# A change to a kernel

A Trainium2 kernel in Tile for eight cores. Each change is traced through the code before it is run; then its result is given, and at the end why.

## The inputs

From the reference program:

~~~python
kernel_name = 'mk_hybrid_d1_jaxref_r8_dc054c'
~~~

The reference program's inputs, by name, type and shape, before any split over the cores:

~~~text
L0_attn_a_x: bfloat16 [1, 2048, 128]
L0_attn_a_Wq: bfloat16 [128, 128]
L0_attn_a_Wk: bfloat16 [128, 128]
L0_attn_a_Wv: bfloat16 [128, 128]
L0_attn_a_Wo: bfloat16 [128, 128]
L0_attn_b_qkv_w: bfloat16 [128, 384]
L0_attn_b_qkv_b: bfloat16 [384]
L0_attn_b_out_w: bfloat16 [128, 128]
L0_attn_b_out_b: bfloat16 [128]
L0_ffn_ln1_g: bfloat16 [128]
L0_ffn_ln1_b: bfloat16 [128]
L0_ffn_Wqkv: bfloat16 [128, 384]
L0_ffn_bqkv: bfloat16 [384]
L0_ffn_Wo: bfloat16 [128, 128]
L0_ffn_bo: bfloat16 [128]
L0_ffn_ln2_g: bfloat16 [128]
L0_ffn_ln2_b: bfloat16 [128]
L0_ffn_gate_w: bfloat16 [128, 8]
L0_ffn_W1: bfloat16 [8, 128, 512]
L0_ffn_b1: bfloat16 [8, 512]
L0_ffn_W2: bfloat16 [8, 512, 128]
L0_ffn_b2: bfloat16 [8, 128]
L0_ffn_rW1: bfloat16 [128, 512]
L0_ffn_rb1: bfloat16 [512]
L0_ffn_rW2: bfloat16 [512, 128]
L0_ffn_rb2: bfloat16 [128]
L0_ffn_coef_w: bfloat16 [128, 2]
L0_ffn_coef_b: bfloat16 [2]
~~~

## The kernel

This version passes the check below. Parts that the changes do not touch are left out, as marked.

~~~python
import numpy as np
import concourse.bass as bass
import concourse.tile as tile
from concourse import mybir
from concourse.kernels.custom_comms.mesh import tile_mesh_allgather_device, tile_mesh_alltoall_device
F32 = mybir.dt.float32
F32R = mybir.dt.float32r
BF = mybir.dt.bfloat16
F16 = mybir.dt.float16
AF = mybir.ActivationFunctionType
ALU = mybir.AluOpType
AX = mybir.AxisListType
G8 = [list(range(8))]
SHIFT = 113.0
SCALE = float(1.0 / np.sqrt(8.0))
BIG = 3.0e38
VOFF = (0, 17, 51, 102)
def input_shard_spec():
    return {}
def _const_table():
    c = np.zeros((128, 512), np.float32)
    p = np.arange(128)
# ... lines 23 to 35 left out
def _rank_table():
    t = np.zeros((8, 128, 16), np.float32)
    for r in range(8):
        t[r, :, 0] = r
        t[r, :, 1:9] = (np.arange(8) < r).astype(np.float32)[None, :]
    return t
def kernel(tc, ins, outs):
    nc = tc.nc
    I = {k.replace("L0_", ""): v for k, v in ins.items()}
# ... lines 45 to 48 left out
    V = nc.vector
    P = nc.gpsimd
    A = nc.scalar
    class Pe:
        def __init__(self):
            self.us = 0.0
        def matmul(self, out, lhsT, rhs, **kw):
            cols = 1
            for n in rhs.shape[1:]:
                cols *= n
            f = 2.0 if lhsT.dtype == F32 else 0.25 if lhsT.shape[0] == 32 else 1.0
            self.us += max(0.03 * min(f, 1.0), cols * 0.00054 * f)
            return nc.tensor.matmul(out, lhsT=lhsT, rhs=rhs, **kw)
        def transpose(self, *a):
            self.us += 0.14
            return nc.tensor.transpose(*a)
    T = Pe()
    import contextlib
    es = contextlib.ExitStack()
    with es:
        cst = es.enter_context(tc.tile_pool(name="cst", bufs=1))
        wk = es.enter_context(tc.tile_pool(name="wk", bufs=2))
        pp = es.enter_context(tc.tile_pool(name="pp", bufs=4))
        psS = es.enter_context(tc.tile_pool(name="psS", bufs=3, space=bass.MemoryType.PSUM))
        psT = es.enter_context(tc.tile_pool(name="psT", bufs=1, space=bass.MemoryType.PSUM))
        psO = es.enter_context(tc.tile_pool(name="psO", bufs=1, space=bass.MemoryType.PSUM))
        class Flow:
            class At(float):
                pass
            def __init__(self):
                self.now = 0.0
                self.act = 0.0
                self.table = "exp"
                self.nS = 0
                self.free = [0.0] * 3
                self.freeT = 0.0
                self.urgent = lambda: False
                self.warm = False
                self.free3 = False
                self.items = []
                self.chains = []
                self.lock = None
                self.moe = False
            def actop(self, us, table="exp"):
                t = max(self.act, self.now + T.us + 0.2)
                if table != self.table:
                    t += 1.3
                    self.table = table
                self.act = t + us
                self.free[self.nS % 3] = self.act + 0.15
                return self.act
            def at(self, us):
                return Flow.At(self.now + T.us + us)
            def slots(self, n):
                return max(self.free[(self.nS + 1 + k) % 3] for k in range(n))
            def push(self, steps):
                for qk, pvs in steps:
                    box = []
                    pend = getattr(self, "pend", [])
                    self.items.append(["qk", lambda: self.slots(2), (lambda q=qk, b=box: b.extend(q()))])
                    self.items.extend(pend)
                    self.pend = [["pv", (lambda b=box, n=n: b[n][1] + 0.2), (lambda b=box, n=n, f=f: f(b[n][0]))]
                                 for n, f in enumerate(pvs)]
            def flush(self):
                self.items.extend(getattr(self, "pend", []))
                self.pend = []
            def start(self, gen, name="c", ready=0.0, gate=None, after=0):
                ch = {"name": name, "n": 0, "after": after, "gen": gen, "t": max(ready, self.now), "gate": gate, "done": False, "val": None}
                self.chains.append(ch)
                return ch
            @property
            def loose(self):
                return self.free3 or self.urgent()
            def spend(self):
                self.now += T.us
                T.us = 0.0
            def adv(self, ch):
                ch["n"] += 1
                if self.warm and self.loose:
                    self.idle(ch["t"] - self.now)
                self.now = max(self.now, ch["t"])
                with nc.named_scope(f'{ch["name"]}_{ch["n"]}'):
                    try:
# ... lines 132 to 138 left out
                if callable(r):
                    ch["gate"], r = r, 0.0
                ch["t"] = float(r) if isinstance(r, Flow.At) else self.now + (r or 0.0)
            def tick(self):
                live = [c for c in self.chains if c["gate"] is None or c["gate"]()]
                for c in live:
                    if c["gate"] is not None:
                        c["gate"] = None
                        c["t"] = max(c["t"], self.now + 0.9)
                head = self.items[0] if self.items else None
                if head and head[0] == "qk" and self.lock is not None:
                    head = None
                for c in live:
                    if not self.loose:
                        c["t"] = max(c["t"], self.freeT)
                best = min(live, key=lambda c: (max(c["t"], self.now), c["after"])) if live else None
                ready = head[1]() if head else None
                if head is None or best is None:
                    first = best is None
                elif self.urgent():
                    first = max(self.now, ready) + (0.45 if head[0] == "qk" else 1.1) <= best["t"] + 0.25
                else:
                    first = ready <= max(self.now, best["t"]) and (
                        best["t"] > self.now or (head[0] == "qk" and self.act < self.now + 0.5))
                if head and first:
                    self.now = max(self.now, ready)
                    self.items.pop(0)
                    head[2]()
# ... lines 167 to 171 left out
            def idle(self, gap):
                n = int(gap * 0.8 / 0.08)
                if n > 2:
                    s = S5(0.08 * n)
                    for _ in range(n):
                        T.matmul(s[:, 0:128], lhsT=zeros[:, 0:128], rhs=zeros[:, 0:128], start=True, stop=True)
            def drain(self, ch):
                while not ch["done"]:
                    self.tick()
                return ch["val"]
            def until(self, left=0):
                while len(self.items) > left:
                    self.tick()
        fl = Flow()
        def S():
            fl.nS += 1
            return psS.tile([128, 1024], F32, name="S", tag="S")
        def S5(us=0.9):
            end = fl.now + T.us + us
            if fl.loose and fl.slots(1) < fl.freeT:
                t = S()
                fl.free[fl.nS % 3] = end
                return t
            fl.freeT = end
            return psT.tile([128, 512], F32, name="T", tag="T")
        xx = cst.tile([128, 4, 128], BF, name="xx")
# ... lines 198 to 202 left out
        ct = cst.tile([128, 512], F32, name="ct")
        nc.scalar.dma_start(out=ct[:], in_=ctab[:, :])
        rt = cst.tile([128, 16], F32, name="rt")
        nc.sync.dma_start(out=rt[:], in_=rtab[bass.ds(pid, 1), :, :].rearrange("e p f -> (e p) f"))
        wla = cst.tile([128, 4, 128], BF, name="wla")
        for n in (1, 0, 2, 3):
            nc.scalar.dma_start(out=wla[:, n, :], in_=I["attn_a_W" + "qkvo"[n]][:, :])
        wqkv = cst.tile([128, 384], BF, name="wqkv")
        nc.sync.dma_start(out=wqkv[:], in_=I["ffn_Wqkv"][:, :])
        wof = cst.tile([128, 128], BF, name="wof")
        nc.sync.dma_start(out=wof[:], in_=I["ffn_Wo"][:, :])
        qkvw = cst.tile([128, 384], BF, name="qkvw")
        nc.sync.dma_start(out=qkvw[:], in_=I["attn_b_qkv_w"][:, :])
        outw = cst.tile([128, 128], BF, name="outw")
        nc.sync.dma_start(out=outw[:], in_=I["attn_b_out_w"][:, :])
        gw = cst.tile([128, 10], BF, name="gw")
        nc.sync.dma_start(out=gw[:, 0:8], in_=I["ffn_gate_w"][:, :])
        nc.sync.dma_start(out=gw[:, 8:10], in_=I["ffn_coef_w"][:, :])
        colb = cst.tile([128, 8], BF, name="colb")
        for n, k in enumerate(("ln1_g", "ln1_b", "ln2_g", "ln2_b")):
            nc.sync.dma_start(out=colb[:, n : n + 1], in_=I["ffn_" + k].rearrange("(p o) -> p o", o=1))
        nc.sync.dma_start(out=colb[:, 4:5], in_=I["ffn_bqkv"][256:384].rearrange("(p o) -> p o", o=1))
        brow = cst.tile([128, 1424], BF, name="brow")
        B1, B2, BO, BLIN, BOUT, BQ, BC = 0, 512, 640, 768, 1152, 1280, 1408
        w1 = cst.tile([128, 9, 512], BF, name="w1")
        w2 = cst.tile([128, 9, 4, 128], BF, name="w2")
        def load_biases():
            P.memset(brow[:], 0.0)
            P.memset(brow[0:2, BLIN : BLIN + 256], 1.0)
            for o in (0, 32):
                nc.sync.dma_start(out=brow[o : o + 8, B1 : B1 + 512], in_=I["ffn_b1"][:, :])
                nc.sync.dma_start(out=brow[o + 8 : o + 9, B1 : B1 + 512], in_=I["ffn_rb1"].rearrange("(o f) -> o f", o=1))
            nc.sync.dma_start(out=brow[0:8, B2 : B2 + 128], in_=I["ffn_b2"][:, :])
            nc.sync.dma_start(out=brow[8:9, B2 : B2 + 128], in_=I["ffn_rb2"].rearrange("(o f) -> o f", o=1))
            nc.sync.dma_start(out=brow[0:1, BO : BO + 128], in_=I["ffn_bo"].rearrange("(o f) -> o f", o=1))
            nc.sync.dma_start(out=brow[0:1, BLIN : BLIN + 384], in_=I["attn_b_qkv_b"].rearrange("(o f) -> o f", o=1))
            nc.sync.dma_start(out=brow[0:1, BOUT : BOUT + 128], in_=I["attn_b_out_b"].rearrange("(o f) -> o f", o=1))
            nc.sync.dma_start(out=brow[0:1, BQ : BQ + 128], in_=I["ffn_bqkv"][0:128].rearrange("(o f) -> o f", o=1))
            nc.sync.dma_start(out=brow[0:1, BC + 8 : BC + 10], in_=I["ffn_coef_b"].rearrange("(o f) -> o f", o=1))
        def load_experts(after):
            ld = []
            for e in range(0, 8, 2):
                ld.append(nc.sync.dma_start(out=w1[:, e : e + 2, :], in_=I["ffn_W1"][e : e + 2].rearrange("e d f -> d e f")))
                ld.append(nc.sync.dma_start(
                    out=w2[:, e : e + 2], in_=I["ffn_W2"][e : e + 2].rearrange("e (c p) d -> p e c d", p=128)))
            ld.append(nc.sync.dma_start(out=w1[:, 8, :], in_=I["ffn_rW1"][:, :]))
            ld.append(nc.sync.dma_start(out=w2[:, 8], in_=I["ffn_rW2"].rearrange("(c p) d -> p c d", p=128)))
            for d in ld:
                tc.add_manual_dep(d.ins, after.ins.name,
                                  mybir.DependencyInfo(mybir.DependencyClass.Sync, mybir.DependencyReason.DATA),
                                  reason="expert weights behind the first exchange")
        ident = ct[:, 0:128]
        sq, sk = ct[:, 128:129], ct[:, 129:130]
        hmask = ct[:, 146:162]
        nhalf = ct[:, 162:178]
        econ = ct[:, 178:188]
        mone = ct[:, 224:225]
        identb = cst.tile([128, 128], BF, name="identb")
        V.tensor_copy(identb[:], ident)
        zeros = cst.tile([128, 512], F16, name="zeros")
        V.memset(zeros[:], 0.0)
        ones = cst.tile([128, 128], F16, name="ones")
        V.memset(ones[:], 1.0)
        cmask = cst.tile([128, 16], F32, name="cmask")
        V.tensor_scalar(cmask[:], ct[:, 130:146], rt[:, 0:1], BIG, op0=ALU.is_le, op1=ALU.mult)
        lmask = ct[:, 256:384]
        ohe = cst.tile([128, 9, 128], F16, name="ohe")
        colf = cst.tile([128, 8], F32, name="colf")
        g1c, b1c, g2c, b2c = (colf[:, n : n + 1] for n in range(4))
        bvx = cst.tile([128, 128], BF, name="bvx")
        hmb = cst.tile([128, 4], BF, name="hmb")
        pmb = cst.tile([128, 8], BF, name="pmb")
        wpad = {}
        for nm in ("ka", "qa", "kf", "qf", "bq", "bqa", "bk"):
            t = cst.tile([128, 16, 32], BF, name="wp_" + nm)
            if nm in ("ka", "qa", "bqa", "bk"):
                V.memset(t[:], 0.0)
            wpad[nm] = t
        V.memset(wpad["bk"][0:1, :, 24:25], 1.0)
        V.memset(wpad["bqa"][0:1, :, 24:25], -SHIFT)
        def dup(dst, src, parts=128):
            V.tensor_copy(
                dst[:parts, :, 0:24].rearrange("p h (t d) -> p h t d", t=3),
                src.rearrange("p (h d) -> p h d", d=8).unsqueeze(2).to_broadcast([parts, 16, 3, 8]),
            )
        wvo = cst.tile([128, 256], BF, name="wvo")
        wva, woa = wvo[:, 0:128], wvo[:, 128:256]
        def turn(ns):
            sw = S5()
            for k, n in enumerate(ns):
                T.matmul(sw[:, 128 * k : 128 * k + 128], lhsT=wla[:, n, :], rhs=identb[:], start=True, stop=True)
            return sw
        wvf = wqkv[:, 256:384]
        def late_consts():
            for nm in ("kf", "qf", "bq"):
                P.memset(wpad[nm][:], 0.0)
            dup(wpad["kf"], wqkv[:, 128:256])
            dup(wpad["qf"], wqkv[:, 0:128])
            dup(wpad["bq"], brow[0:1, BQ : BQ + 128], 1)
            V.memset(wpad["bq"][0:1, :, 24:25], -SHIFT)
            V.tensor_copy(colf[:, 0:5], colb[:, 0:5])
            V.tensor_copy(bvx[:], colb[:, 4:5].to_broadcast([128, 128]))
            P.tensor_copy(ohe[:], ct[:, 229:238].unsqueeze(2).to_broadcast([128, 9, 128]))
            V.tensor_copy(hmb[:], ct[:, 225:229])
            V.tensor_copy(pmb[:], rt[:, 1:9])
        sets = []
        for n in range(3):
            k = cst.tile([128, 8, 4, 128], F16, name=f"K{n}")
            t = cst.tile([128, 8, 4, 170], F32R, name=f"V{n}")
            sets.append((k, t))
        def clear(n):
            t = sets[n][1][:].rearrange("p r g x -> p (r g) x")
            end = 0
            for i in range(4):
                f = VOFF[i] + 17 * i
                if f > end:
                    P.tensor_copy(t[:, :, end:f], zeros[:, 0:1].unsqueeze(2).to_broadcast([128, 32, f - end]))
                P.tensor_copy(t[:, :, f + 16 : f + 17], ones[:, 0:32].unsqueeze(2))
                end = f + 17
        def stats(x, n=1):
            mv = wk.tile([128, n, 2], F32, name="mv", tag=f"mv{n}")
            st = wk.tile([128, n, 6], F32, name="st", tag=f"st{n}")
            for k in range(n):
                V.bn_stats(st[:, k, :], x[:, k, :])
                V.bn_aggr(mv[:, k, :], st[:, k, :])
            return mv
        def rpow(mv, n, mul, add):
            v = wk.tile([128, n], F32, name="ve", tag=f"ve{n}")
            r = wk.tile([128, n], F32, name="rr", tag=f"rr{n}")
            V.tensor_scalar(v[:], mv[:, :, 1], mul, add, op0=ALU.mult, op1=ALU.add)
            fl.pow = P.tensor_tensor(r[:], v[:], nhalf[:, 0:n], op=ALU.pow)
            return r
        def norm(dst, x, mv, r, k=0):
            V.tensor_scalar(dst, x, mv[:, k, 0:1], r[:, k : k + 1], op0=ALU.subtract, op1=ALU.mult)
        def split(src, hi, lo, act=False):
            if act:
                A.copy(hi, src)
            else:
                V.tensor_copy(hi, src)
            V.tensor_tensor(lo, src, hi, op=ALU.subtract)
        def expand(dst, src, s):
            hi = wk.tile([128, 512], F16, name="hi", tag="exp")
            for c, p in zip((0, 256), src):
                if fl.loose:
                    A.copy(hi[:, c : c + 256], p)
                    fl.actop(0.4, fl.table)
                else:
                    V.tensor_copy(hi[:, c : c + 256], p)
            for c, p in zip((0, 256), src):
                V.scalar_tensor_tensor(dst[:, c : c + 256], hi[:, c : c + 256], s, p, op0=ALU.mult, op1=ALU.add)
        Qs = [cst.tile([128, 4, 128], F16, name=f"Q{n}") for n in range(2)]
        def padded(sh, w, bias):
            s = S5(2.6)
            halves = [s[:, 0:256], S5(2.6)[:, 0:256] if fl.loose else s[:, 256:512]]
            for g in range(4):
                o = halves[g // 2][:, 128 * (g % 2) : 128 * (g % 2) + 128]
                T.matmul(o, lhsT=w[:, 4 * g : 4 * g + 4, :], rhs=sh[:, 0, :], start=True, stop=False)
                T.matmul(o, lhsT=w[:, 4 * g : 4 * g + 4, :], rhs=sh[:, 1, :], start=False, stop=False)
                T.matmul(o, lhsT=bias[:, 4 * g : 4 * g + 4, :], rhs=ones[:], start=False, stop=True)
            return halves
        def qproj(Q, sh, w, bias):
            s = padded(sh, w, bias)
            expand(Q[:].rearrange("p g t -> p (g t)"), s, sq)
        def k_share(st, sh, wkp):
            s = padded(sh, wkp, wpad["bk"])
            kp = wk.tile([128, 512], F16, name="kp", tag="kp")
            expand(kp, s, sk)
            tile_mesh_allgather_device(
                tc, st[0][:].rearrange("p r g t -> p r (g t)"), kp[:], "R p f -> S p R f", replica_groups=G8)
        def v_share(sh, wv):
            s = S5()
            o = s[:, 0:128]
            T.matmul(o, lhsT=sh[:, 0, :], rhs=wv, start=True, stop=False)
            T.matmul(o, lhsT=sh[:, 1, :], rhs=wv, start=False, stop=True)
            vp = wk.tile([128, 16, 2, 8], F16, name="vp", tag="vp")
            split(o.rearrange("p (h d) -> p h d", d=8), vp[:, :, 0, :], vp[:, :, 1, :])
            vg = wk.tile([128, 8, 256], F16, name="vg", tag="vg")
            tile_mesh_allgather_device(
                tc, vg[:], vp[:].rearrange("p h t d -> p (h t d)"), "R p f -> S p R f", replica_groups=G8, stream="v")
            return vg
        def v_spread(st, vg):
            ins = None
            for i in range(4):
                f = VOFF[i] + 17 * i
                ins = V.tensor_copy(st[1][:, :, :, f : f + 16].rearrange("p r g x -> p (r g) x"),
                                    vg[:].rearrange("p r (g i x) -> p (r g) i x", g=4, i=4)[:, :, i, :])
            return ins
        class Out:
            def __init__(self):
                self.t = None
                self.sb = None
            def pv(self, Vt, kb, g, i, rhs, c0, c1):
                if self.t is None:
                    self.t = psO.tile([128, 512], F32, name="O", tag="O")
                    T.matmul(self.t[:68, :], lhsT=zeros[:, 0:68], rhs=zeros[:], start=True, stop=False, skip_group_check=True)
                T.matmul(
                    self.t[: 17 * (i + 1), 128 * g + c0 : 128 * g + c1],
                    lhsT=Vt[:, kb, g, VOFF[i] : VOFF[i] + 17 * (i + 1)],
                    rhs=rhs,
                    start=False,
                    stop=False,
                    skip_group_check=True,
                )
            def end(self):
                T.matmul(self.t[:68, 0:128], lhsT=zeros[:, 0:68], rhs=zeros[:, 0:128], start=False, stop=True, skip_group_check=True)
                self.sb = wk.tile([68, 512], F32, name="osb", tag="osb")
                V.tensor_copy(self.sb[:], self.t[:68, :])
        def step(Q, st, O, units, last, masked=()):
# ... lines 411 to 413 left out
            def qk():
# ... lines 415 to 425 left out
                for s in ss:
                    fl.nS += 1
                    pt = pp.tile([128, 1024], F32R, name="P", tag="P")
# ... lines 429 to 441 left out
            def pvs(n):
                def f(pt):
                    for b in range(2):
                        o = 512 * b
                        for (kb, c), w in zip(units, wide):
                            for g in range(4):
                                O.pv(Vt, kb, g, 2 * n + b, pt[:, o : o + w], c, 128)
                                o += w
                    if last and n == 1:
                        O.end()
                return f
            return qk, [pvs(0), pvs(1)]
        def seg(Q, st, O, last):
            return [step(Q, st, O, [(kb, 0)], last and kb == 7) for kb in range(8)]
        def causal(Q, st, O):
            return [step(Q, st, O, [(kb, 16 * kb) for kb in kbs], kbs[-1] == 7, kbs)
                    for kbs in ((0,), (1,), (2,), (3,), (4, 5), (6, 7))]
        def context(O):
# ... lines 460 to 464 left out
            rs = wk.tile([128, 4, 4], F32, name="rs", tag="rs")
            V.reciprocal(rs[:].rearrange("p g i -> p (g i)"), t[:, :, 16])
            guard(rs)
            c = wk.tile([128, 128], F32, name="ctx", tag="ctx")
# ... lines 469 to 474 left out
        good = cst.tile([128, 6, 16], F16, name="good")
        guards = []
        def guard(rs):
            if len(guards) == 6:
                return
            lo = wk.tile([128, 16], F32, name="glo", tag="glo")
            f = rs[:].rearrange("p g i -> p (g i)")
            P.tensor_scalar(lo[:], f, 1e-33, None, op0=ALU.is_ge)
            hi = wk.tile([128, 16], F32, name="ghi", tag="ghi")
            P.tensor_scalar(hi[:], f, 1e32, None, op0=ALU.is_le)
            P.tensor_tensor(good[:, len(guards), :], lo[:], hi[:], op=ALU.mult)
            guards.append(f)
        verdict = []
        def judge():
            s = S5()
            T.matmul(s[:, 0:96], lhsT=ones[:], rhs=good[:].rearrange("p n c -> p (n c)"), start=True, stop=True)
            n = cst.tile([128, 8], F32, name="gn")
            V.memset(n[:], 0.0)
            V.tensor_reduce(n[:, 0:1], s[:, 0:96], axis=AX.X, op=ALU.add)
            every = cst.tile([128, 8, 8], F32, name="gv")
            tile_mesh_allgather_device(tc, every[:], n[:], "R p f -> S p R f", replica_groups=G8, stream="v")
            m = cst.tile([1, 1], F32, name="gm")
            V.tensor_reduce(m[:], every[0:1, :, 0], axis=AX.X, op=ALU.min)
            bad = cst.tile([1, 1], mybir.dt.int32, name="bad")
            V.tensor_scalar(bad[:], m[:], 128.0 * 96.0 - 0.5, None, op0=ALU.is_lt)
            verdict.append(bad)
        def turned(c):
            s2 = S5()
            T.transpose(s2[:, 0:128], c[:], ident)
            ch = wk.tile([128, 2, 128], F16, name="ch", tag="ch")
            split(s2[:, 0:128], ch[:, 0, :], ch[:, 1, :])
            yield 0.95
            return ch
        def doubly(x):
            mv = stats(x[:].unsqueeze(1))
            r = rpow(mv, 1, 1.0 + 1e-5, 1e-10)
            z = wk.tile([128, 128], F32, name="z", tag="z")
            norm(z[:], x[:], mv, r)
            yield 2.5
            s = S5()
            T.transpose(s[:, 0:128], z[:], ident)
            xg = wk.tile([128, 128], F32, name="xg", tag="xg")
            V.tensor_scalar(xg[:], s[:, 0:128], g1c, b1c, op0=ALU.mult, op1=ALU.add)
            sh = wk.tile([128, 2, 128], F16, name="sh", tag="sh")
            split(xg[:], sh[:, 0, :], sh[:, 1, :])
            yield 1.0
            return sh
        def unorm(x):
            mv = stats(x[:].unsqueeze(1))
            r = rpow(mv, 1, 1.0, 1e-5)
            u = wk.tile([128, 128], F32, name="u", tag="u", bufs=4)
            norm(u[:], x[:], mv, r)
            return u
        def ffn_tail(O, xres, after=None, hold=False):
            u = unorm(xres)
            fl.warm = True
            ch = yield from context(O)
            s = S5()
            o = s[:, 0:128]
            T.matmul(o, lhsT=ch[:, 0, :], rhs=wof[:], start=True, stop=False)
            T.matmul(o, lhsT=ch[:, 1, :], rhs=wof[:], start=False, stop=False)
            T.matmul(o, lhsT=bvx[:], rhs=wof[:], start=False, stop=False)
            T.matmul(o, lhsT=ones[:], rhs=brow[:, BO : BO + 128], start=False, stop=True)
            h = wk.tile([128, 128], F32, name="h", tag="h")
            V.tensor_tensor(h[:], o, u[:], op=ALU.add)
            acc = wk.tile([128, 128], F32, name="acc", tag="acc")
            P.tensor_tensor(acc[:], h[:], xres[:], op=ALU.add)
            mv = stats(h[:].unsqueeze(1))
            r = rpow(mv, 1, 1.0, 1e-5)
            t = wk.tile([128, 128], F32, name="t", tag="t")
            norm(t[:], h[:], mv, r)
            yield 2.7
            s = S5()
            T.transpose(s[:, 0:128], t[:], ident)
            xt = wk.tile([128, 128], F32, name="xt", tag="xt")
            V.tensor_scalar(xt[:], s[:, 0:128], g2c, b2c, op0=ALU.mult, op1=ALU.add)
            xs = wk.tile([128, 2, 128], F16, name="xs", tag="xs")
            split(xt[:], xs[:, 0, :], xs[:, 1, :])
            yield 1.2
            s = S5()
            o = s[:, 0:10]
            T.matmul(o, lhsT=xs[:, 0, :], rhs=gw[:], start=True, stop=False)
            T.matmul(o, lhsT=xs[:, 1, :], rhs=gw[:], start=False, stop=False)
            T.matmul(o, lhsT=ones[:], rhs=brow[:, BC : BC + 10], start=False, stop=True)
            lg = wk.tile([128, 10], F32, name="lg", tag="lg")
            V.tensor_copy(lg[:], o)
            mx = wk.tile([128, 2], F32, name="mx", tag="mx")
            V.tensor_reduce(mx[:, 0:1], lg[:, 0:8], axis=AX.X, op=ALU.max)
            V.tensor_reduce(mx[:, 1:2], lg[:, 8:10], axis=AX.X, op=ALU.max)
            d = wk.tile([128, 10], F32, name="d", tag="d")
            V.tensor_scalar(d[:, 0:8], lg[:, 0:8], mx[:, 0:1], None, op0=ALU.subtract)
            V.tensor_scalar(d[:, 8:10], lg[:, 8:10], mx[:, 1:2], None, op0=ALU.subtract)
            ex = wk.tile([128, 10], F32, name="ex", tag="ex")
            P.tensor_tensor(ex[:], econ, d[:], op=ALU.pow)
            sm = wk.tile([128, 2], F32, name="sm", tag="sm")
            V.tensor_reduce(sm[:, 0:1], ex[:, 0:8], axis=AX.X, op=ALU.add)
            V.tensor_reduce(sm[:, 1:2], ex[:, 8:10], axis=AX.X, op=ALU.add)
            ri = wk.tile([128, 2], F32, name="ri", tag="ri")
            V.reciprocal(ri[:], sm[:])
            gc = wk.tile([128, 2], F32, name="gc", tag="gc")
            V.tensor_scalar(gc[:], ex[:, 8:10], ri[:, 1:2], None, op0=ALU.mult)
            V.tensor_tensor(gc[:, 0:1], gc[:, 0:1], ri[:, 0:1], op=ALU.mult)
            w = wk.tile([128, 8], F32, name="w", tag="w")
            V.tensor_scalar(w[:], lg[:, 0:8], mx[:, 0:1], gc[:, 0:1], op0=ALU.is_equal, op1=ALU.mult)
            if after is not None:
                after()
            if hold:
                yield lambda: not fl.items
            if fl.moe:
                yield lambda: not fl.moe
            fl.moe = True
            fl.warm = False
            he = wk.tile([128, 36, 128], F16, name="he", tag="he", bufs=1)
            hf = he[:].rearrange("p u t -> p (u t)")
            w1f = w1[:].rearrange("p e f -> p (e f)")
            def hidden(u0, n):
                s = S()
                for j in sorted(range(n), key=lambda j: (j % 4, j)):
                    e, c = divmod(u0 + j, 4)
                    r = slice(32 * (j // 4), 32 * (j // 4) + 32)
                    T.matmul(s[:, 128 * j : 128 * j + 128], lhsT=brow[r, B1 + 128 * c : B1 + 128 * c + 128], rhs=ohe[r, e, :],
                             start=j % 4 == 0, stop=False, skip_group_check=True)
                for j in range(n):
                    k = (u0 + j) * 128
                    T.matmul(s[:, 128 * j : 128 * j + 128], lhsT=w1f[:, k : k + 128], rhs=xs[:, 0, :], start=False, stop=True,
                             skip_group_check=True)
                A.activation(hf[:, u0 * 128 : (u0 + n) * 128], s[:, 0 : 128 * n], AF.Gelu)
                return fl.actop(0.05 + 128 * n * 0.000834, "gelu")
            def second(s, e0, n):
                for j in range(n):
                    e = e0 + j
                    o = s[:, 128 * j : 128 * j + 128]
                    for c in range(4):
                        T.matmul(o, lhsT=he[:, 4 * e + c, :], rhs=w2[:, e, c, :], start=c == 0, stop=False)
                    T.matmul(o, lhsT=ohe[:, e, :], rhs=brow[:, B2 : B2 + 128], start=False, stop=True)
                for j in range(n):
                    e = e0 + j
                    sc = w[:, e : e + 1] if e < 8 else gc[:, 1:2]
                    V.scalar_tensor_tensor(acc[:], s[:, 128 * j : 128 * j + 128], sc, acc[:], op0=ALU.mult, op1=ALU.add)
            fl.lock = he
            te = []
            for u0, n in ((32, 4), (0, 8), (8, 8), (16, 8), (24, 8)):
                te.append(hidden(u0, n))
                if u0 == 24:
                    fl.lock = None
                if 8 <= u0 < 32:
                    e, n = ((8, 1), (0, 2), (2, 2))[u0 // 8 - 1]
                    yield Flow.At(te[-3] + 0.2)
                    second(S5(), e, n)
                yield Flow.At(fl.slots(1))
            yield Flow.At(te[3] + 0.2)
            second(S5(), 4, 2)
            yield Flow.At(te[4] + 0.2)
            second(S5(), 6, 2)
            fl.moe = False
            yield 0.6
            return acc
        def attn1_tail(O, h, st):
            ch = yield from context(O)
            s = S5()
            o = s[:, 0:128]
            T.matmul(o, lhsT=ch[:, 0, :], rhs=woa, start=True, stop=False)
            T.matmul(o, lhsT=ch[:, 1, :], rhs=woa, start=False, stop=True)
            x1 = wk.tile([128, 128], F32, name="x1", tag="x1")
            V.tensor_tensor(x1[:], o, xo[:, h, :], op=ALU.add)
            sx = cst.tile([128, 8, 32], F32, name=f"sx{h}")
            gen = doubly(x1)
            yield next(gen)
            s = S5()
            T.transpose(s[:, 0:128], x1[:], ident)
            V.tensor_copy(sx[:, :, 0:16], s[:, 0:128].rearrange("p (s j) -> p s j", s=8))
            yield 0.0
            sh = yield from gen
            V.tensor_copy(sx[:, :, 16:32].bitcast(F16).rearrange("p s (t j) -> p s t j", t=2),
                          sh[:].rearrange("p t (s j) -> p s t j", s=8))
            rx = cst.tile([128, 8, 32], F32, name=f"rx{h}")
            tile_mesh_alltoall_device(tc, rx[:], sx[:], replica_groups=G8, stream="x")
            k_share(st, sh, wpad["kf"])
            ta, tk = fl.at(4.0), fl.at(6.0)
            yield 0.0
            vg = v_share(sh, wvf)
            qs = wk.tile([128, 2, 128], F16, name="qs", tag="qs")
            for t in range(2):
                V.tensor_copy(
                    qs[:, t, :].rearrange("p (j r) -> p j r", r=8),
                    rx[:, :, 16 + 8 * t : 24 + 8 * t].bitcast(F16).rearrange("p r j -> p j r"))
            rx2 = wk.tile([128, 16, 8], F32, name="rx2", tag="rx2")
            V.tensor_copy(rx2[:], rx[:, :, 0:16].rearrange("p r j -> p j r"))
            yield ta
            q = Qs[h]
            qproj(q, qs, wpad["qf"], wpad["bq"])
            yield 1.5
            s = S5()
            T.transpose(s[:, 0:128], rx2[:].rearrange("p j r -> p (j r)"), ident)
            x1o = cst.tile([128, 128], F32, name=f"x1o{h}")
            V.tensor_copy(x1o[:], s[:, 0:128])
            v_spread(st, vg)
            yield tk
            return q, x1o
        def linear_local(x, h):
            mv = stats(x[:].unsqueeze(1))
            r = rpow(mv, 1, 1.0, 1e-5)
            z = wk.tile([128, 128], F32, name="z", tag="z")
            norm(z[:], x[:], mv, r)
            yield 2.2
            s = S5()
            T.transpose(s[:, 0:128], z[:], ident)
            xh = wk.tile([128, 128], F16, name="xlh", tag="xlh")
# ... lines 683 to 685 left out
            for n in range(2):
                o = s[:, 128 * n : 128 * n + 128]
                T.matmul(o, lhsT=qkvw[:, 128 * n : 128 * n + 128], rhs=xh[:], start=True, stop=False)
                T.matmul(o, lhsT=brow[:, BLIN + 128 * n : BLIN + 128 * n + 128], rhs=ones[:], start=False, stop=True)
            t = s[:, 512:768]
            T.matmul(t, lhsT=xh[:], rhs=qkvw[:, 128:384], start=True, stop=False)
            T.matmul(t, lhsT=ones[:], rhs=brow[:, BLIN + 128 : BLIN + 384], start=False, stop=True)
            em = wk.tile([128, 384], F32, name="em", tag="em", bufs=1)
            A.activation(em[:, 256:384], t[:, 0:128], AF.Exp, bias=mone)
            A.activation(em[:, 0:256], s[:, 0:256], AF.Exp, bias=mone)
            te = fl.actop(0.6)
            fl.free[fl.nS % 3] = te + 1.2
            va = wk.tile([128, 16, 9], BF, name="va", tag="va")
            V.memset(va[:, :, 8:9], 1.0)
            V.tensor_copy(va[:, :, 0:8], t[:, 128:256].rearrange("p (h d) -> p h d", d=8))
            qk = wk.tile([128, 384], BF, name="qkl", tag="qkl")
            V.scalar_tensor_tensor(qk[:, 256:384], em[:, 256:384], 1.0, t[:, 0:128], op0=ALU.min, op1=ALU.max)
            V.scalar_tensor_tensor(qk[:, 0:256], em[:, 0:256], 1.0, s[:, 0:256], op0=ALU.min, op1=ALU.max)
            yield Flow.At(te + 0.6)
            s2 = S5()
            T.matmul(s2[:, 0:144], lhsT=qk[:, 256:384], rhs=va[:].rearrange("p h d -> p (h d)"), start=True, stop=True)
            cb = cst.tile([128, 16, 9], BF, name=f"cb{h}")
            V.tensor_tensor(cb[:], s2[:, 0:144].rearrange("p (h d) -> p h d", d=9),
                            hmask.unsqueeze(2).to_broadcast([128, 16, 9]), op=ALU.mult)
            gc = cst.tile([128, 8, 144], BF, name=f"gC{h}")
# ... lines 711 to 713 left out
            qx = wk.tile([128, 4, 128], BF, name="qx", tag="qx", bufs=1)
            at = wk.tile([128, 16, 128], BF, name="at", tag="vg")
# ... lines 716 to 729 left out
            qm = wk.tile([128, 8, 128], BF, name="qm", tag="qm", bufs=1)
# ... lines 731 to 733 left out
        def linear_tail(x, loc, box, h):
# ... lines 735 to 747 left out
            dn = wk.tile([128, 16], F32, name="dn", tag="dn")
            V.tensor_scalar(dn[:], sv[:, :, 8], 1e-6, None, op0=ALU.add)
            V.reciprocal(dn[:], dn[:])
            c = wk.tile([128, 128], F32, name="ctx", tag="ctx")
# ... lines 752 to 760 left out
            x3 = cst.tile([128, 128], F32, name=f"x3{h}")
# ... lines 762 to 777 left out
        def mid(O, x1o, h, box):
            x2 = yield from ffn_tail(O, x1o)
            loc = yield from linear_local(x2, h)
            box[h] = loc[3]
            return (yield from linear_tail(x2, loc, box, h))
        def spread(h, box):
            vg, tv = box[2 + h]
            yield tv
            v_spread(sets[KV2[h]], vg)
        def final(O, x3, h):
            y = yield from ffn_tail(O, x3, judge if h and not verdict else None, hold=not h)
            yb = cst.tile([128, 128], BF, name=f"yb{h}")
            V.tensor_copy(yb[:], y[:])
            yg = wk.tile([128, 8, 128], BF, name="yg", tag="vg")
            tile_mesh_allgather_device(tc, yg[:], yb[:], "R p f -> S p R f", replica_groups=G8, stream="x")
            nc.sync.dma_start(out=ov[h], in_=yg[:])
        def first_parts(n):
            mv, r = mvr[n // 2]
            z = wk.tile([128, 128], F32, name="z", tag="z")
            norm(z[:], xx[:, n, :], mv, r, n % 2)
            yield 0.0
            s = S5()
            T.transpose(s[:, 0:128], z[:], ident)
            qs = wk.tile([128, 2, 128], F16, name="qs", tag="qs")
            split(s[:, 0:128], qs[:, 0, :], qs[:, 1, :])
            yield 0.95
            return qs
        def keys_in(h):
            sh = yield from first_parts(h)
            k_share(sets[h], sh, wpad["ka"])
            tk = fl.at(5.2)
            yield 0.0
            vg = v_share(sh, wva)
            tv = fl.at(5.3)
            yield tk
            yield tv
            return v_spread(sets[h], vg)
        def queries_in(h):
            qs = yield from first_parts(2 + h)
            qproj(Qs[h], qs, wpad["qa"], wpad["bqa"])
        with tc.manual_schedule(engines={mybir.EngineType.PE, mybir.EngineType.Activation, mybir.EngineType.DVE}):
# ... lines 819 to 847 left out
            OA, OB = Out(), Out()
# ... lines 849 to 852 left out
        with tc.manual_schedule(engines={mybir.EngineType.PE, mybir.EngineType.Activation}):
# ... lines 854 to 860 left out
            fl.push(causal(Qs[1], sets[1], OB))
            b = fl.start(attn1_tail(OB, 1, sets[KV1[1]]), "f1B", gate=lambda: OB.sb is not None)
            fl.until(6)
            q0, x10 = fl.drain(a)
            FA, FB = Out(), Out()
# ... lines 866 to 870 left out
            box = {}
            a = fl.start(mid(FA, x10, 0, box), "mA", gate=lambda: FA.sb is not None)
            b = fl.start(mid(FB, x11, 1, box), "mB", gate=lambda: FB.sb is not None)
            fl.urgent = lambda: FB.sb is not None
            q0, x30 = fl.drain(a)
            v = fl.start(spread(0, box), "vA")
            fl.until()
            GA, GB = Out(), Out()
# ... lines 879 to 882 left out
            fl.free3 = False
            fl.urgent = lambda: False
            fl.push(seg(q0, sets[KV2[1]], GA, True))
            fl.push(seg(q1, sets[KV2[0]], GB, False) + seg(q1, sets[KV2[1]], GB, True))
            fl.flush()
            fl.drain(v)
            a = fl.start(final(GA, x30, 0), "lA", gate=lambda: GA.sb is not None, after=1)
            b = fl.start(final(GB, x31, 1), "lB", gate=lambda: GB.sb is not None)
            fl.until()
            fl.free3 = True
# ... lines 893 to 895 left out
        def summed(Q, parts):
            O = Out()
            for g in range(4):
                for i in range(4):
                    mx = wk.tile([128, 2], F32, name="smx", tag="smx")
                    sb = []
                    for n, (st, msk) in enumerate(parts):
# ... lines 903 to 906 left out
                        t = pp.tile([128, 1024], F32, name="P", tag="P")
                        if msk:
                            V.tensor_tensor(t[:], s[:], far[:], op=ALU.add)
                        else:
                            V.tensor_copy(t[:], s[:])
                        V.tensor_reduce(mx[:, n : n + 1], t[:], axis=AX.X, op=ALU.max)
                        sb.append(t)
                    sh = wk.tile([128, 1], F32, name="ssh", tag="ssh")
                    V.tensor_reduce(sh[:], mx[:, 0 : len(parts)], axis=AX.X, op=ALU.max)
                    for (st, _), t in zip(parts, sb):
                        V.tensor_scalar(t[:], t[:], sh[:], None, op0=ALU.subtract)
                        A.activation(t[:], t[:], AF.Exp, scale=SCALE)
                        for b in range(2):
                            s = S5()
                            for c in range(4):
                                T.transpose(s[:, 128 * c : 128 * c + 128], t[:, 512 * b + 128 * c : 512 * b + 128 * c + 128], ident)
                            pt = wk.tile([128, 512], F32R, name="pt", tag="vg")
                            V.tensor_copy(pt[:], s[:, 0:512])
                            for c in range(4):
                                O.pv(st[1], 4 * b + c, g, i, pt[:, 128 * c : 128 * c + 128], 0, 128)
            O.end()
            return O
        def alone(gen):
            while True:
                try:
                    next(gen)
                except StopIteration as e:
                    return e.value
        with tc.If(again == 1):
            far = wk.tile([128, 1024], F32, name="far", tag="he", bufs=1)
            P.iota(far[:], pattern=[[1, 1024]], base=0, channel_multiplier=-8, allow_small_or_imprecise_dtypes=True)
            V.tensor_scalar(far[:], far[:], rt[:, 0:1], -1e30, op0=ALU.is_gt, op1=ALU.mult)
            for h in range(2):
                alone(keys_in(h))
                alone(queries_in(h))
            OA = summed(Qs[0], [(sets[0], True)])
            OB = summed(Qs[1], [(sets[0], False), (sets[1], True)])
            q0, x10 = alone(attn1_tail(OA, 0, sets[KV1[0]]))
            q1, x11 = alone(attn1_tail(OB, 1, sets[KV1[1]]))
            parts = [(sets[n], False) for n in KV1]
            FA, FB = summed(q0, parts), summed(q1, parts)
            q0, x30 = alone(mid(FA, x10, 0, box))
            q1, x31 = alone(mid(FB, x11, 1, box))
            alone(spread(0, box))
            alone(spread(1, box))
            parts = [(sets[n], False) for n in KV2]
            GA, GB = summed(q0, parts), summed(q1, parts)
# ... lines 954 to 956 left out
~~~

## The check

Each version is built for the chip and then run in the instruction-level simulator with its race detector on. The run must end, and the outputs must be finite and agree with the reference within bounds. A version can fail by a data race, a semaphore race, a deadlock, NaN or inf, wrong values, a read of memory that it has not written, or a refusal by the build. The simulator fills memory that was never written with NaN and refuses most reads of bytes that still belong to an earlier tile. Tile gives a tile its slot at its first write; tiles of one tag take their slots in the order in which the code first writes them, while other ready work may be reordered; a deadlock over slots is found when the kernel is built.

## Change 1, to the kernel above

~~~diff
--- before.py
+++ after.py
@@ -88,7 +88,6 @@
                 self.items = []
                 self.chains = []
                 self.lock = None
-                self.moe = False
             def actop(self, us, table="exp"):
                 t = max(self.act, self.now + T.us + 0.2)
                 if table != self.table:
@@ -263,6 +262,8 @@
         V.memset(zeros[:], 0.0)
         ones = cst.tile([128, 128], F16, name="ones")
         V.memset(ones[:], 1.0)
+        order = cst.tile([128, 8], F32, name="order")
+        P.iota(order[:], pattern=[[-1, 8]], base=8, channel_multiplier=0, allow_small_or_imprecise_dtypes=True)
         cmask = cst.tile([128, 16], F32, name="cmask")
         V.tensor_scalar(cmask[:], ct[:, 130:146], rt[:, 0:1], BIG, op0=ALU.is_le, op1=ALU.mult)
         lmask = ct[:, 256:384]
@@ -551,6 +552,20 @@
             xs = wk.tile([128, 2, 128], F16, name="xs", tag="xs")
             split(xt[:], xs[:, 0, :], xs[:, 1, :])
             yield 1.2
+            he = wk.tile([128, 8, 128], F16, name="he", tag="he")
+            hf = he[:].rearrange("p u t -> p (u t)")
+            w1f = w1[:].rearrange("p e f -> p (e f)")
+            def shared(s):
+                for c in range(4):
+                    T.matmul(s[:, 128 * c : 128 * c + 128], lhsT=brow[0:32, B1 + 128 * c : B1 + 128 * c + 128], rhs=ohe[0:32, 8, :],
+                             start=c == 0, stop=False, skip_group_check=True)
+                for c in range(4):
+                    k = (32 + c) * 128
+                    T.matmul(s[:, 128 * c : 128 * c + 128], lhsT=w1f[:, k : k + 128], rhs=xs[:, 0, :], start=False, stop=True,
+                             skip_group_check=True)
+            def gelu(s, c0, c1):
+                A.activation(hf[:, c0:c1], s, AF.Gelu)
+                return fl.actop(0.05 + (c1 - c0) * 0.000834, "gelu")
             s = S5()
             o = s[:, 0:10]
             T.matmul(o, lhsT=xs[:, 0, :], rhs=gw[:], start=True, stop=False)
@@ -558,8 +573,41 @@
             T.matmul(o, lhsT=ones[:], rhs=brow[:, BC : BC + 10], start=False, stop=True)
             lg = wk.tile([128, 10], F32, name="lg", tag="lg")
             V.tensor_copy(lg[:], o)
-            mx = wk.tile([128, 2], F32, name="mx", tag="mx")
+            mx = wk.tile([128, 4], F32, name="mx", tag="mx")
             V.tensor_reduce(mx[:, 0:1], lg[:, 0:8], axis=AX.X, op=ALU.max)
+            tie = wk.tile([128, 8], F32, name="tie", tag="tie")
+            V.scalar_tensor_tensor(tie[:], lg[:, 0:8], mx[:, 0:1], order[:], op0=ALU.is_equal, op1=ALU.mult)
+            V.tensor_reduce(mx[:, 2:3], tie[:], axis=AX.X, op=ALU.max)
+            oh = wk.tile([128, 8], BF, name="oh", tag="oh")
+            V.tensor_scalar(oh[:], tie[:], mx[:, 2:3], None, op0=ALU.is_equal)
+            if after is not None:
+                after()
+            early = fl.loose and not hold
+            if early:
+                s1 = S5(1.2)
+                shared(s1)
+                gelu(s1[:, 0:512], 0, 512)
+            yield 1.0
+            xm = wk.tile([128, 8, 128], F16, name="xm", tag="xm")
+            oht = wk.tile([8, 128], BF, name="oht", tag="oht")
+            n = 2 if fl.loose else 1
+            for b in range(0, 2, n):
+                s = S() if n == 2 else S5()
+                for k in range(4 * n):
+                    e = 4 * b + k
+                    T.matmul(s[:, 128 * k : 128 * k + 128], lhsT=oh[:, e : e + 1].to_broadcast([128, 128]), rhs=identb[:],
+                             start=True, stop=True)
+                for k in range(0, 4 * n, 4):
+                    e = 4 * b + k
+                    V.tensor_tensor(xm[:, e : e + 4, :], s[:, 128 * k : 128 * k + 512].rearrange("p (e t) -> p e t", t=128),
+                                    xs[:, 0, :].unsqueeze(1).to_broadcast([128, 4, 128]), op=ALU.mult)
+                if n == 2:
+                    fl.free[fl.nS % 3] = fl.now + T.us + 1.5
+                else:
+                    yield 0.9
+            s = S5()
+            T.matmul(s[0:8, 0:128], lhsT=oh[:], rhs=identb[:], start=True, stop=True)
+            V.tensor_copy(oht[:], s[0:8, 0:128])
             V.tensor_reduce(mx[:, 1:2], lg[:, 8:10], axis=AX.X, op=ALU.max)
             d = wk.tile([128, 10], F32, name="d", tag="d")
             V.tensor_scalar(d[:, 0:8], lg[:, 0:8], mx[:, 0:1], None, op0=ALU.subtract)
@@ -575,58 +623,50 @@
             V.tensor_scalar(gc[:], ex[:, 8:10], ri[:, 1:2], None, op0=ALU.mult)
             V.tensor_tensor(gc[:, 0:1], gc[:, 0:1], ri[:, 0:1], op=ALU.mult)
             w = wk.tile([128, 8], F32, name="w", tag="w")
-            V.tensor_scalar(w[:], lg[:, 0:8], mx[:, 0:1], gc[:, 0:1], op0=ALU.is_equal, op1=ALU.mult)
-            if after is not None:
-                after()
+            V.tensor_scalar(w[:], oh[:], gc[:, 0:1], None, op0=ALU.mult)
+            yield 0.5
             if hold:
                 yield lambda: not fl.items
-            if fl.moe:
-                yield lambda: not fl.moe
-            fl.moe = True
             fl.warm = False
-            he = wk.tile([128, 36, 128], F16, name="he", tag="he", bufs=1)
-            hf = he[:].rearrange("p u t -> p (u t)")
-            w1f = w1[:].rearrange("p e f -> p (e f)")
-            def hidden(u0, n):
-                s = S()
-                for j in sorted(range(n), key=lambda j: (j % 4, j)):
-                    e, c = divmod(u0 + j, 4)
-                    r = slice(32 * (j // 4), 32 * (j // 4) + 32)
-                    T.matmul(s[:, 128 * j : 128 * j + 128], lhsT=brow[r, B1 + 128 * c : B1 + 128 * c + 128], rhs=ohe[r, e, :],
-                             start=j % 4 == 0, stop=False, skip_group_check=True)
-                for j in range(n):
-                    k = (u0 + j) * 128
-                    T.matmul(s[:, 128 * j : 128 * j + 128], lhsT=w1f[:, k : k + 128], rhs=xs[:, 0, :], start=False, stop=True,
+            def second(e0, n, sc):
+                s = S5(1.2)
+                h0 = 0 if e0 == 8 else 4
+                for c in range(4):
+                    T.matmul(s[:, 0 : 128 * n], lhsT=he[:, h0 + c, :], rhs=w2[:, e0 : e0 + n, c, :], start=c == 0,
+                             stop=c == 3 and e0 < 8, skip_group_check=True)
+                if e0 == 8:
+                    T.matmul(s[:, 0:128], lhsT=ohe[:, 8, :], rhs=brow[:, B2 : B2 + 128], start=False, stop=True,
                              skip_group_check=True)
-                A.activation(hf[:, u0 * 128 : (u0 + n) * 128], s[:, 0 : 128 * n], AF.Gelu)
-                return fl.actop(0.05 + 128 * n * 0.000834, "gelu")
-            def second(s, e0, n):
-                for j in range(n):
-                    e = e0 + j
-                    o = s[:, 128 * j : 128 * j + 128]
-                    for c in range(4):
-                        T.matmul(o, lhsT=he[:, 4 * e + c, :], rhs=w2[:, e, c, :], start=c == 0, stop=False)
-                    T.matmul(o, lhsT=ohe[:, e, :], rhs=brow[:, B2 : B2 + 128], start=False, stop=True)
-                for j in range(n):
-                    e = e0 + j
-                    sc = w[:, e : e + 1] if e < 8 else gc[:, 1:2]
-                    V.scalar_tensor_tensor(acc[:], s[:, 128 * j : 128 * j + 128], sc, acc[:], op0=ALU.mult, op1=ALU.add)
-            fl.lock = he
-            te = []
-            for u0, n in ((32, 4), (0, 8), (8, 8), (16, 8), (24, 8)):
-                te.append(hidden(u0, n))
-                if u0 == 24:
-                    fl.lock = None
-                if 8 <= u0 < 32:
-                    e, n = ((8, 1), (0, 2), (2, 2))[u0 // 8 - 1]
-                    yield Flow.At(te[-3] + 0.2)
-                    second(S5(), e, n)
+                    T.matmul(s[:, 128:256], lhsT=oht[:], rhs=brow[0:8, B2 : B2 + 128], start=True, stop=True,
+                             skip_group_check=True)
+                for j, c in enumerate(sc):
+                    V.scalar_tensor_tensor(acc[:], s[:, 128 * j : 128 * j + 128], c, acc[:], op0=ALU.mult, op1=ALU.add)
+            if not early:
                 yield Flow.At(fl.slots(1))
-            yield Flow.At(te[3] + 0.2)
-            second(S5(), 4, 2)
-            yield Flow.At(te[4] + 0.2)
-            second(S5(), 6, 2)
-            fl.moe = False
+            s = S5(2.8) if early else S()
+            if not early:
+                shared(s)
+            c1 = 0 if early else 512
+            for c in range(4):
+                T.matmul(s[:, c1 + 128 * c : c1 + 128 * c + 128], lhsT=brow[0:8, B1 + 128 * c : B1 + 128 * c + 128], rhs=oht[:],
+                         start=c == 0, stop=False, skip_group_check=True)
+            for e in range(8):
+                for c in range(4):
+                    k = (4 * e + c) * 128
+                    T.matmul(s[:, c1 + 128 * c : c1 + 128 * c + 128], lhsT=w1f[:, k : k + 128], rhs=xm[:, e, :], start=False,
+                             stop=e == 7, skip_group_check=True)
+            te = gelu(s[:, 0 : c1 + 512], 512 - c1, 1024)
+            if early:
+                second(8, 1, (gc[:, 1:2], gc[:, 0:1]))
+            yield Flow.At(te + 0.2)
+            second(0, 4, [w[:, e : e + 1] for e in range(0, 4)])
+            if not early:
+                yield 0.6
+                second(8, 1, (gc[:, 1:2], gc[:, 0:1]))
+            yield 0.0
+            second(4, 2, [w[:, e : e + 1] for e in range(4, 6)])
+            yield 0.0
+            second(6, 2, [w[:, e : e + 1] for e in range(6, 8)])
             yield 0.6
             return acc
         def attn1_tail(O, h, st):
@@ -933,7 +973,7 @@
                 except StopIteration as e:
                     return e.value
         with tc.If(again == 1):
-            far = wk.tile([128, 1024], F32, name="far", tag="he", bufs=1)
+            far = wk.tile([128, 1024], F32, name="far", tag="far", bufs=1)
             P.iota(far[:], pattern=[[1, 1024]], base=0, channel_multiplier=-8, allow_small_or_imprecise_dtypes=True)
             V.tensor_scalar(far[:], far[:], rt[:, 0:1], -1e30, op0=ALU.is_gt, op1=ALU.mult)
             for h in range(2):
~~~

### Trace

1. The diff, in order.
 - `self.moe` goes from `Flow`.
 - New `cst` tile `order` [128, 8] F32, written by `P.iota`.
 - `he` becomes [128, 8, 128] F16 under tag "he" without `bufs=1`, with helpers `shared` and `gelu`.
 - `mx` widens to 4 columns; new `tie`, `oh`; `after()` moves up; `early` is added.
 - New `xm` [128, 8, 128] F16 and `oht` [8, 128] BF, fed by PSUM tiles from `S()` or `S5()`.
 - `w` comes from `oh`; the `moe` gate and `fl.lock = he` go.
 - The expert loop is rewritten around one routed hidden block.
 - `far` gets its own tag "far".

2. Does `order` choose one expert? `base=8`, step -1 gives 8, 7, ..., 1. `tie` is that value where the logit equals `mx[:, 0:1]`, otherwise 0. `mx[:, 2:3]` is at least 1, so `oh` is one-hot on the first maximum. `mx[:, 2:3]` and `tie` are written just before they are read.

3. Is `xm` right? `lhsT=oh[:, e : e + 1].to_broadcast([128, 128])` with `identb` gives oh[t, e] in every output partition. Both operands are BF in SBUF, and the output is 128 fp32 columns. The vector multiply has one PSUM input and one SBUF input. With n = 2, e runs 0 to 7 in one S tile of two banks. With n = 1, b = 0 covers 0 to 3 and b = 1 covers 4 to 7. Each product is complete in its own columns, so a later `start=True` in the bank harms none.

4. Are the hidden columns consistent? Early: `s1` fills hf 0:512, then c1 = 0 and `gelu(s[:, 0:512], 512, 1024)`. Otherwise c1 = 512 and `gelu(s[:, 0:1024], 0, 1024)`. Blocks 0..3 are shared and 4..7 routed in both cases, as `h0` expects. Only c = 0 has `start`, which clears the bank's bits; c = 1..3 then overwrite clear bits, and e = 0..7 accumulate. In the late case the second group sits in the other bank.

5. Do biases and weights agree? `oht` is the transpose of `oh`, so `brow[0:8, B1...]` gives the chosen bias. In `second(8, ...)`, columns 0:128 are the shared output, scaled by `gc[:, 1:2]`; columns 128:256 are the chosen b2, scaled by `gc[:, 0:1]`. `start=True` at columns 128:256 comes after the first group's last matmul. The calls on 0..3, 4..5 and 6..7 use `w`, which is zero off the chosen expert. The rhs `w2[:, e0:e0+n, c, :]` has at most 512 columns, one bank.

6. Can the removed lock or gate leave a cycle? Every new PSUM tile is written and read before the next yield, so none is held across a resume. `he` and `xm` have two slots for the two chains that run at once, where the old single `he` needed `moe`. No wait on a later trace line appears. The move of `after()` crosses no yield, so `judge` runs in the same resume as before.

7. Does the build still find room? The changed bytes per partition: `he` 9216 becomes 2 x 2048 = 4096; `xm` adds 4096; `oht` adds 512; `far`, formerly inside the "he" slot, adds 4096; `tie`, `oh` and `order` add 64 + 64 + 32 = 160. The net growth is 12960 - 9216 = 3744.

8. The total, tiles rounded to 32 B. Persistent tiles:
 - Inputs, weights, biases and constants through `wpad` and `wvo`: about 40512, counting `xo` as 1024 because its line is left out.
 - K 3 x 8192 = 24576; V 3 x 21760 = 65280; Q 2048.
 - The guard tiles 544; `sx` and `rx` 4096; `x1o` 1024; `cb` 576; `gC` 4608; `x3` 1024; `yb` 512.
 - With `order`: about 144832. `pp` is 4 x 4096 = 16384.

9. The printed `wk` tiles, before the changed ones:
 - Statistics about 600; exp 2048; kp 2048; vp 1024; vg 8192; osb 4096.
 - rs, ctx, guards and ch 2432; z, xg and sh 3072; u 2048.
 - h, acc, t, xt and xs 5120; router scraps about 640; x1, qs and rx2 3072.
 - xlh 512; em 1536; va 576; qkl 1536; qx 1024; qm 2048; the rest about 256.
 - This is 41880. The changed tiles add 4096 + 4096 + 4096 + 512 + 128 = 12928, giving 54808.

10. Sum: 144832 + 16384 + 54808 = 216024 bytes. The Trainium skill's SBUF page gives 224 KiB active and about 208 KiB usable after the descriptor scratch, which is 212992. The printed tiles alone pass that by about 3032. The version before stands at 216024 - 3744 = 212280, about 712 under, which agrees with its having been built.

11. How firm is this? Some lines of `linear_local`, `linear_tail`, `context` and the setup are left out; tiles in them, if any, can only add, apart from the 1024 assumed for `xo`. Without that, the sum is still 2008 over. If unseen tiles exceed the slack, the real limit is somewhat above 208 KiB, and the page says "about". The older code saved space visibly: `far` in the "he" slot, `at` and `pt` under "vg", `bufs=1` on `em`, `qx` and `qm`. That fits a kernel close to its limit.

12. Remaining places. `oht` has only partitions 0:8, and only those are read. K = 8 operands start at partition 0, and the full-height matmuls next to them include that row group, so they are not separate row tiles. `far` is written before `summed` reads it. Activation outputs go to SBUF in F16, and no reduction writes a narrow dtype.

13. Weighing. The arithmetic, flags, column maps and slot order close in steps 2 to 6. The one open fault is space: a 3744-byte growth on a kernel whose printed tiles already come within a kilobyte of 208 KiB. An allocation failure would come before any simulation and on every schedule. The forecast is a refusal by the build, with the doubt resting on the exact limit and any unseen tiles.

Verdict before the run: the build refuses it (chance of passing: 40 in 100).

### Result

The version was refused by the build.

~~~text
ValueError: Not enough space for pool "pp" with 16 kb per partition, max_allocated=0 in MemoryType.SB. There was 13.84375 kb per partition left
Pool allocated at kernel.py:89
~~~

## Trying a fix

Steps 7 to 10 found this. Pool "pp" needs 16 KiB, 13.84375 KiB remain: 2208 bytes short. The new "far" tag costs 4096. Joining `xm` to `he` makes each "he" slot 4096 bytes, so `far` fits inside one and both chains keep a slot.

~~~diff
--- before.py
+++ after.py
@@ -553,5 +553,5 @@
             split(xt[:], xs[:, 0, :], xs[:, 1, :])
             yield 1.2
-            he = wk.tile([128, 8, 128], F16, name="he", tag="he")
+            he = wk.tile([128, 16, 128], F16, name="he", tag="he")
             hf = he[:].rearrange("p u t -> p (u t)")
             w1f = w1[:].rearrange("p e f -> p (e f)")
@@ -589,5 +589,5 @@
                 gelu(s1[:, 0:512], 0, 512)
             yield 1.0
-            xm = wk.tile([128, 8, 128], F16, name="xm", tag="xm")
+            xm = he[:, 8:16, :]
             oht = wk.tile([8, 128], BF, name="oht", tag="oht")
             n = 2 if fl.loose else 1
@@ -974,5 +974,5 @@
                     return e.value
         with tc.If(again == 1):
-            far = wk.tile([128, 1024], F32, name="far", tag="far", bufs=1)
+            far = wk.tile([128, 1024], F32, name="far", tag="he")
             P.iota(far[:], pattern=[[1, 1024]], base=0, channel_multiplier=-8, allow_small_or_imprecise_dtypes=True)
             V.tensor_scalar(far[:], far[:], rt[:, 0:1], -1e30, op0=ALU.is_gt, op1=ALU.mult)
~~~

Before, `he`, `xm` and `far` took 4096 bytes each; now two slots of 4096 hold all three. The saving of 4096 covers the missing 2208 and leaves 1888. The hidden columns stay in blocks 0 to 7 and the masked inputs in 8 to 15. Each of two chains has one slot, and `far` is last read before the fallback's `mid` writes one. The risk left is a second fault that the refusal hid, in operand shapes or scheduling. Chance of passing: 77 in 100.

The patched version passed the check.

The run confirms that the build now places `pp` and that this schedule passes with `he`, `xm` and `far` in one tag; the patched version was not run on a chip. It cures the shortage and keeps the routed block, but gives up separate release: the bytes of `xm` stay held until the last read of the hidden blocks. The run prints no remaining room, so 1888 bytes is arithmetic, not a reading.

## Why change 1 failed

A pool is refused when the partition has less room left than its slots ask for. The message gives that rule, and it counts reserved slots, whether or not their tiles are ever alive together. `pp` is opened after `cst` and `wk`, so it meets the shortage that those two bring.

Before the change `far` lay inside the single 9216-byte "he" slot and cost nothing. The net growth is 3744 bytes and the shortage 2208, so the earlier kernel had 1536 to spare.

On a chip. The build refuses this version, so no program exists and nothing reaches a chip.

The trace in hindsight. The forecast was right. Step 7 decided it: its net growth of 3744 bytes recounts exactly. Step 10 gives two margins that miss the build's own. The shortage is 2208, not "about 3032", and the earlier kernel had 1536 to spare, not "about 712", from 3744 - 2208. Both came from setting a partly estimated sum against exactly 212992 bytes, with `xo` assumed. Step 13's "within a kilobyte" rests on the second margin, and the real room was 1536. Step 11 left open whether the real limit was high enough to take the growth, since unseen tiles can only add; the result settles that the growth did not fit. It does not show how the 824-byte difference divides between the sum and the limit. The patched version passed, so the shortage hid no second fault that this check finds in the code that the patch keeps.

To carry over. When a change adds a tag, moves a tile out of a shared tag, or alters a tag's largest tile or its `bufs`, add up the slots each tag now reserves, and set the net growth against the room left for the pools opened later.
